# A change to a kernel

A Trainium2 kernel in raw Bass. Each change is traced through the code before it is run; then its result is given, and at the end why.

## The inputs

The reference program's inputs, by name, type and shape:

~~~text
x: float32 [32, 256, 128]
adj: float32 [32, 256, 256]
L0_gnn_w_se: float32 [3, 128]
L0_gnn_b_se: float32 [3]
L0_gnn_conv1_w: float32 [128, 128, 1]
L0_gnn_bn1_g: float32 [128]
L0_gnn_bn1_b: float32 [128]
L0_gnn_bn1_m: float32 [128]
L0_gnn_bn1_v: float32 [128]
L0_gnn_conv2_w: float32 [128, 128, 17]
L0_gnn_bn2_g: float32 [128]
L0_gnn_bn2_b: float32 [128]
L0_gnn_bn2_m: float32 [128]
L0_gnn_bn2_v: float32 [128]
L0_gnn_w_msg: float32 [128, 128]
L0_gnn_b_msg: float32 [128]
L0_gnn_w_ih: float32 [384, 256]
L0_gnn_b_ih: float32 [384]
L0_gnn_w_hh: float32 [384, 128]
L0_gnn_b_hh: float32 [384]
L0_ffn_gate_w: float32 [128, 16]
L0_ffn_gate_b: float32 [16]
L0_ffn_w1: float32 [16, 128, 256]
L0_ffn_w2: float32 [16, 128, 256]
L0_ffn_w3: float32 [16, 256, 128]
L1_gnn_W_t: float32 [128, 128]
L1_gnn_b_t: float32 [128]
L1_gnn_W_h: float32 [128, 128]
L1_gnn_theta: float32 [128, 128]
L1_ffn_gate_w: float32 [128, 8]
L1_ffn_gate_b: float32 [8]
L1_ffn_w1: float32 [8, 128, 512]
L1_ffn_b1: float32 [8, 512]
L1_ffn_w2: float32 [8, 512, 128]
L1_ffn_b2: float32 [8, 128]
L2_gnn_W_rel: float32 [128, 128]
L2_gnn_b_rel: float32 [128]
L2_gnn_W_root: float32 [128, 128]
L2_gnn_ln_gamma: float32 [128]
L2_gnn_ln_beta: float32 [128]
L2_ffn_W_fx: float32 [512, 128]
L2_ffn_b_fx: float32 [512]
L2_ffn_W_x: float32 [512, 128]
L2_ffn_b_x: float32 [512]
L2_ffn_W_slice: float32 [64, 64]
L2_ffn_b_slice: float32 [64]
L2_ffn_temperature: float32 [1, 8, 1, 1]
L2_ffn_hy_in_w: float32 [1168, 512]
L2_ffn_hy_conv_w: float32 [640, 3]
L2_ffn_hy_conv_b: float32 [640]
L2_ffn_hy_dt_bias: float32 [8]
L2_ffn_hy_A_log: float32 [8]
L2_ffn_hy_D: float32 [8]
L2_ffn_hy_fcD_w: float32 [8, 512]
L2_ffn_hy_norm_w: float32 [512]
L2_ffn_hy_out_w: float32 [512, 512]
L2_ffn_out_w: float32 [128, 512]
L2_ffn_out_b: float32 [128]
L3_gnn_Wq: float32 [128, 128]
L3_gnn_Wk: float32 [128, 128]
L3_gnn_Wv: float32 [128, 128]
L3_gnn_Wo: float32 [128, 128]
L3_gnn_bo: float32 [128]
L3_ffn_ln1_w: float32 [128]
L3_ffn_ln2_w: float32 [128]
L3_ffn_wq: float32 [128, 128]
L3_ffn_wk: float32 [64, 128]
L3_ffn_wv: float32 [64, 128]
L3_ffn_wo: float32 [128, 128]
L3_ffn_router_w: float32 [8, 128]
L3_ffn_w1: float32 [8, 341, 128]
L3_ffn_w2: float32 [8, 128, 341]
L3_ffn_w3: float32 [8, 341, 128]
~~~

## The kernel

This version passes the check below. Parts that the changes do not touch are left out, as marked.

~~~python
from contextlib import ExitStack
import numpy as np
import concourse.bass as bass
from concourse import mybir
F32 = mybir.dt.float32
F32R = mybir.dt.float32r
BF16 = mybir.dt.bfloat16
I32 = mybir.dt.int32
U32 = mybir.dt.uint32
ALU = mybir.AluOpType
ACT = mybir.ActivationFunctionType
AX = mybir.AxisListType
# ... lines 13 to 19 left out
TURNS = GRAPHS * NODES // TURN
# ... lines 21 to 85 left out
    for _ in range(4):
# ... lines 87 to 122 left out
def phase_gnn0(nc, c):
# ... lines 124 to 133 left out
    by_parity = "p (n two) -> p two n"
    with ExitStack() as ctx:
        def sb(name, shape):
            return ctx.enter_context(nc.sbuf_tensor("g0_" + name, shape, F32))
# ... lines 138 to 141 left out
        def sbr(name, shape):
            return ctx.enter_context(nc.sbuf_tensor("g0_" + name, shape, F32R))
# ... lines 144 to 164 left out
        hT_ps, hT_ready = sem("hT_ps"), sem("hT_ready")
# ... lines 166 to 182 left out
        route = Route(nc, c, "ffn0", c.moe, ctx, B[2], B[2], B[2])
        with nc.Block() as block:
# ... lines 185 to 215 left out
            def _(v):
# ... lines 217 to 264 left out
                def turn(t, par, first, last):
# ... lines 266 to 300 left out
                    if not first:
                        route.vector_shift(v, t - 1, 1 - par, before)
# ... lines 303 to 306 left out
                    halves = hT[par][:].rearrange(by_parity, two=2)
# ... lines 308 to 315 left out
                    v.scalar_tensor_tensor(q[:], B[1][:], scale2, beside[:].rearrange("p two n -> p (two n)"), ALU.mult, ALU.add).then_inc(xpre_ready, 1)
# ... lines 317 to 332 left out
                route.vector_shift(v, TURNS - 1, 1, TURNS)
# ... lines 334 to 339 left out
            def _(a):
                def evac_hT(t, par):
                    a.wait_ge(hT_ps, t + 1)
                    a.activation(hT[par][:], B[0][:], ACT.Copy).then_inc(hT_ready, 1)
# ... lines 344 to 348 left out
                def turn(t, par, first, last):
# ... lines 350 to 353 left out
                    rows = B[1][:].rearrange("p (g n two) -> p two g n", g=2, two=2)
                    for two in range(2):
                        ins = a.activation(c1[:, two, :, SIDE:SIDE + HALF], rows[:, two, :, :], ACT.Relu, bias=shift1, scale=scale1)
# ... lines 357 to 386 left out
                    a.activation(xconv[:].rearrange(by_parity, two=2), q[:].rearrange("p (two n) -> p two n", two=2), ACT.Relu, bias=shift2).then_inc(xconv_ready, 1)
# ... lines 388 to 399 left out
            def _(pe):
# ... lines 401 to 412 left out
                def turn(t, par, first, last):
                    hTp = hT[par]
                    pe.wait_ge(hT_ready, t + 1)
# ... lines 416 to 500 left out
MOE = {
    "ffn0": Experts(16, 256, 2, True),
    "ffn1": Experts(8, 512, 1, False, capacity=int(np.ceil(1.25 * TILES * P / 8))),
    "ffn3": Experts(8, 341, 2, True, eps=1e-9),
# ... lines 505 to 515 left out
LAYOUT["ffn3"] = Layout(ln2=(P, 1), **moe_fields(MOE["ffn3"]))
def phase_moe(nc, c, name):
    m, L = MOE[name], LAYOUT[name]
    w = {n: L.view(c.block[name], n) for n in L.at}
    r = c.moe
# ... lines 521 to 523 left out
def moe_state(nc, c, name, m, r, ctx):
    def sb(n, shape, dt=F32):
        return ctx.enter_context(nc.sbuf_tensor(f"{name}_{n}", shape, dt))
# ... lines 527 to 534 left out
class Route:
    def __init__(self, nc, c, name, r, ctx, rows_bank, logits_bank, rank_bank, in_phase=True, depth=2):
# ... lines 537 to 539 left out
        self.src = c.X1 if name == "ffn3" else c.X
# ... lines 541 to 543 left out
        def sb(n, shape, dt=F32):
            return ctx.enter_context(nc.sbuf_tensor(f"{name}_r_{n}", shape, dt))
# ... lines 546 to 559 left out
        (self.zeroed, self.filled, self.upto_ready, self.merged, self.squared, self.joined, self.rms, self.var_ready,
         self.rstd_ready, self.shift_ready, self.h_ready, self.hT_ps, self.hT_ready, self.logits_ps,
         self.logits_in, self.top_ready, self.shifted, self.first_eq, self.first_ready, self.hot_first, self.left_ready,
         self.second_top, self.second_eq, self.second_weighed, self.second_ready, self.hot_second, self.chosen_ready, self.exp_ready,
         self.den_ready, self.pair_sum, self.pair_eps, self.pair_inv, self.rank_ps, self.counted, self.used_ready,
         self.picked, self.slots_ready, self.inside_ready, self.kept_ready, self.routed) = (sem(n) for n in (
             "zeroed filled upto_ready merged squared joined rms var_ready "
             "rstd_ready shift_ready h_ready hT_ps hT_ready logits_ps "
             "logits_in top_ready shifted first_eq first_ready hot_first left_ready "
             "second_top second_eq second_weighed second_ready hot_second chosen_ready exp_ready "
             "den_ready pair_sum pair_eps pair_inv rank_ps counted used_ready "
             "picked slots_ready inside_ready kept_ready routed").split())
# ... lines 572 to 609 left out
    def vector_shift(self, v, t, par, now):
        m, w = self.m, self.w
        wait_past(v, self.scattered[par], 16 // self.depth * TT * m.top * (t - par))
        v.tensor_scalar(self.h[par][:, :, D], w["token"][:, ds(t * TT, TT)], 0.0, None, ALU.add)
        v.wait_ge(self.rstd_ready, now)
        v.scalar_tensor_tensor(self.shift[:], self.mean[:], -1.0, self.rstd[:], ALU.mult, ALU.mult).then_inc(self.shift_ready, 1)
    def vector_first(self, v, t, par, now):
        w = self.w
        v.wait_ge(self.logits_ps, now)
        if "gate_b" in w:
            v.tensor_tensor(self.left[:], self.of_tiles(self.logits_bank), self.experts_(w["gate_b"]), ALU.add).then_inc(self.logits_in, 1)
        else:
            v.tensor_scalar(self.left[:], self.of_tiles(self.logits_bank), 1.0, None, ALU.mult).then_inc(self.logits_in, 1)
        v.wait_ge(self.logits_in, now)
# ... lines 624 to 629 left out
        first = self.h[par][:, :, D + 1]
# ... lines 631 to 677 left out
    def vector_places(self, v, t, par, now):
# ... lines 679 to 683 left out
        v.tensor_tensor(self.places[:], places, self.hot[:], ALU.mult).then_inc(self.picked, 1)
        v.wait_ge(self.picked, now)
# ... lines 686 to 718 left out
        for par in range(self.depth):
            g.wait_ge(self.scattered[par], 16 * TT * self.m.top * (TURNS // self.depth))
    def scalar_rows(self, a, t, par, waited=False):
# ... lines 722 to 730 left out
    def scalar_hT(self, a, t):
        a.wait_ge(self.hT_ps, t + 1)
        wait_past(a, self.logits_ps, t)
        if "ln2" in self.w:
            a.activation(self.hT[:], self.rows_bank[:], ACT.Copy, scale=self.w["ln2"]).then_inc(self.hT_ready, 1)
        else:
            a.activation(self.hT[:], self.rows_bank[:], ACT.Copy).then_inc(self.hT_ready, 1)
    def scalar_exp(self, a, t):
        m = self.m
        if m.eps or m.top == 1:
            a.wait_ge(self.shifted, t + 1)
            ins = a.activation(self.probs[:], self.logits[:], ACT.Exp)
        if m.top > 1:
            a.wait_ge(self.second_top, t + 1)
            wait_past(a, self.routed, t)
            ins = a.activation(self.second[:], self.key[:], ACT.Exp)
        ins.then_inc(self.exp_ready, 1)
    def tensor_hT(self, pe, t, par):
        pe.wait_ge(self.h_ready, t + 1)
        wait_past(pe, self.hT_ready, t)
        if self.rows_bank is self.rank_bank:
            wait_past(pe, self.picked, t)
        elif self.rows_bank is self.logits_bank:
            wait_past(pe, self.logits_in, t)
# ... lines 755 to 757 left out
    def tensor_logits(self, pe, t):
        E = self.m.count
        pe.wait_ge(self.hT_ready, t + 1)
        wait_past(pe, self.picked if self.logits_bank is self.rank_bank else self.logits_in, t)
# ... lines 762 to 764 left out
    def tensor_rank(self, pe, t):
# ... lines 766 to 769 left out
        wait_past(pe, self.picked, t)
# ... lines 771 to 776 left out
def moe_table(nc, c, name, m, w, r):
    E, B = m.count, c.bank
    with ExitStack() as ctx:
        def sb(n, shape, dt=F32):
            return ctx.enter_context(nc.sbuf_tensor(f"{name}_t_{n}", shape, dt))
# ... lines 782 to 787 left out
        expert, number, first, limit, past, local = (sb(n, [P, 2]) for n in "expert number first limit past local".split())
# ... lines 789 to 859 left out
def moe_experts(nc, c, name, m, w, r):
    E, NCH, B = m.count, m.chunks, c.bank
    Q = 4
    QUADS = m.tiles // Q
# ... lines 864 to 868 left out
    with ExitStack() as ctx:
        def sb(n, shape, dt=F32):
            return ctx.enter_context(nc.sbuf_tensor(f"{name}_e_{n}", shape, dt))
# ... lines 872 to 903 left out
        with nc.Block() as block:
            @block.sync
            def _(sp):
# ... lines 907 to 915 left out
                every_turn(sp, load, QUADS)
            @block.gpsimd
            def _(g):
# ... lines 919 to 925 left out
                every_turn(g, scatter, QUADS)
                for par in range(2):
                    g.wait_ge(scattered[par], 16 * Q * (QUADS // 2))
            @block.vector
            def _(v):
# ... lines 931 to 980 left out
                every_turn(v, quad, QUADS)
                results(QUADS - 1, 1)
            @block.scalar
            def _(a):
# ... lines 985 to 1023 left out
                every_turn(a, quad, QUADS)
            @block.tensor
            def _(pe):
# ... lines 1027 to 1070 left out
                every_turn(pe, quad, QUADS)
                for k in range(LAG):
                    second_product(*unit_before(QUADS, 0, k, LAG))
def moe_combine(nc, c, name, m, w, r):
    ends = name == c.order[-1]
    with ExitStack() as ctx:
        def sb(n, shape, dt=F32):
            return ctx.enter_context(nc.sbuf_tensor(f"{name}_c_{n}", shape, dt))
# ... lines 1079 to 1140 left out
def phase_gnn1(nc, c):
# ... lines 1142 to 1146 left out
    with ExitStack() as ctx:
        def sb(n, shape, dt=F32):
            return ctx.enter_context(nc.sbuf_tensor(f"g1_{n}", shape, dt))
# ... lines 1150 to 1162 left out
        h_ready, hT_ps, hT_ready = sem("h_ready"), sem("hT_ps"), sem("hT_ready")
# ... lines 1164 to 1166 left out
        route = Route(nc, c, "ffn1", c.moe, ctx, B[4], B[4], B[6], depth=4)
        def routed(t):
            return not isinstance(t, int) or t >= 2
        with nc.Block() as block:
# ... lines 1171 to 1188 left out
            def _(v):
# ... lines 1190 to 1202 left out
                def turn(t, four, last):
# ... lines 1204 to 1208 left out
                    if not first:
                        route.vector_shift(v, t - 1, (four + 3) % 4, counted(v, t))
# ... lines 1211 to 1234 left out
                route.vector_shift(v, TURNS - 1, 3, TURNS)
# ... lines 1236 to 1241 left out
            def _(a):
# ... lines 1243 to 1248 left out
                def evac_hT(t, par):
                    a.wait_ge(hT_ps, t + 1)
                    a.activation(hT[par][:], B[0][:], ACT.Copy).then_inc(hT_ready, 1)
# ... lines 1252 to 1294 left out
            def _(pe):
                mm = pe.matmul
                def to_features(t):
                    pe.wait_ge(h_ready, t + 1)
                    wait_past(pe, hT_ready, t)
# ... lines 1300 to 1302 left out
                def front(t, par):
                    pe.wait_ge(hT_ready, t + 1)
# ... lines 1305 to 1340 left out
def phase_gnn2(nc, c):
# ... lines 1342 to 1347 left out
    with ExitStack() as ctx:
        def sb(n, shape, dt=F32):
            return ctx.enter_context(nc.sbuf_tensor(f"g2_{n}", shape, dt))
# ... lines 1351 to 1361 left out
        hT_ps, hT_ready, agg_ps, agg_ready = sem("hT_ps"), sem("hT_ready"), sem("agg_ps"), sem("agg_ready")
        conv_ps, biased, x_sum = sem("conv_ps"), sem("biased"), sem("x_sum")
        with nc.Block() as block:
# ... lines 1365 to 1402 left out
            def _(a):
# ... lines 1404 to 1418 left out
                def turn(t, par, first, last):
                    a.wait_ge(hT_ps, t + 1)
                    a.activation(hT[par][:], B[4 * par][:], ACT.Copy).then_inc(hT_ready, 1)
# ... lines 1422 to 1428 left out
            def _(pe):
                mm = pe.matmul
                def front(t, par):
                    pe.wait_ge(h_ready, t + 1)
                    wait_past(pe, hT_ready, t - 1)
# ... lines 1434 to 1443 left out
                def conv(t, par):
                    wait_past(pe, x_sum, t - 1)
                    pe.wait_ge(hT_ready, t + 1)
# ... lines 1447 to 1467 left out
def phase_ffn2(nc, c):
# ... lines 1469 to 1486 left out
    with ExitStack() as ctx:
        def sb(n, shape, dt=F32):
            return ctx.enter_context(nc.sbuf_tensor(f"f2_{n}", shape, dt))
# ... lines 1490 to 1518 left out
        (setup, filled, differ_ready, wx_ready, fused_ps, fused, a_exp, h_ready, hT_ps, hT_ready, ph_ps, ph_ready, lg_ps,
# ... lines 1520 to 1523 left out
         otT_ready, pm_ps, pm_ready, swT_ps, swT_ready, fin_ps, biased, x_sum) = (sem(n) for n in (
             "setup filled differ_ready wx_ready fused_ps fused a_exp h_ready hT_ps hT_ready ph_ps ph_ready lg_ps "
# ... lines 1526 to 1530 left out
        with nc.Block() as block:
# ... lines 1532 to 1707 left out
            def _(a):
                a.activation(neg_a[:], w["a_log"], ACT.Exp).then_inc(a_exp, 1)
                def evac_hT(t):
                    a.wait_ge(hT_ps, t + 1)
                    a.activation(hT[:], B[0][:], ACT.Copy).then_inc(hT_ready, 1)
# ... lines 1713 to 1789 left out
            def _(pe):
# ... lines 1791 to 1797 left out
                def lg_piece(t, k):
                    if k == 0:
                        pe.wait_ge(hT_ready, t + 1)
                    wait_past(pe, sw_ready, t * TT + k - 1)
                    mm(LG[k % 2][:], hT[:, k * P:(k + 1) * P], logit_w[:], start=True, stop=True).then_inc(lg_ps, 1)
                def swT_piece(t, par, k, pm_turns=None):
                    if k == 0:
                        pe.wait_ge(hT_ready, t + 2 if pm_turns is None else t + 1)
# ... lines 1806 to 1823 left out
                def tail_p(t, more):
                    pe.wait_ge(otT_ready, t + 1)
                    for g in range(2):
                        if g == 1:
                            pe.wait_ge(hT_ready, t + 3 if more else TURNS)
# ... lines 1829 to 1944 left out
def phase_gnn3(nc, c):
# ... lines 1946 to 1949 left out
    NH, VW, QUADS = 8, 32, 4
    MISC, T_BANK, PV, S = (B[0][:], (B[1][:], B[6][:]), B[7][:], [B[i][:] for i in range(2, 6)])
    with ExitStack() as ctx:
        def sb(n, shape, dt=F32):
            return ctx.enter_context(nc.sbuf_tensor(f"{name}_{n}", shape, dt))
# ... lines 1955 to 1967 left out
        (fill, h_ready, bo_added, hT_ps, hT_ready, q_ps, q_ready, k_ps, k_ready, v_ps, v_ready, sc_ps, low_ready, exp_ready,
         pt_ps, pt_ready, pv_ps, oe_ready, oT_ps, rsum_ready, on_ready, onT_ps, onT_ready, fin_ps, x_sum) = (sem(n) for n in (
             "fill h_ready bo_added hT_ps hT_ready q_ps q_ready k_ps k_ready v_ps v_ready sc_ps low_ready exp_ready "
             "pt_ps pt_ready pv_ps oe_ready oT_ps rsum_ready on_ready onT_ps onT_ready fin_ps x_sum").split())
        def quad_before(t, par, q, first, do):
            if q > 0:
                do(t, par, q - 1)
            elif not first:
                do(t - 1, 1 - par, QUADS - 1)
        with nc.Block() as block:
            @block.sync
            def _(sp):
                def load(t, par, first, last):
                    if not first:
                        wait_past(sp, pt_ready, (t - 1) * 4 * QUADS)
# ... lines 1983 to 1994 left out
            def _(v):
# ... lines 1996 to 2000 left out
                def scores_low(t, q):
                    n = t * QUADS + q
                    v.wait_ge(sc_ps, n + 1)
                    for j in range(4):
                        v.tensor_reduce(low[q % 2][:, j, :], S[j].rearrange("p (q k) -> p q k", q=2), AX.X, ALU.min).then_inc(low_ready, 1)
                def evac_T(t, par, q, units):
                    n = t * QUADS + q
                    g = q // 2
                    if q == 0 and units[0] == 0:
                        v.wait_ge(adj_ready[par], 8 * (t - par) + 16)
                    if units[0] == 0:
                        wait_past(v, pv_ps, n - 1)
                    for j in units:
                        v.wait_ge(pt_ps, 4 * n + j + 1)
                        v.scalar_tensor_tensor(probT[q % 2][:, j, :, :], adj[par][:, 2 * g:2 * g + 2, :], 1e-6,
                                               T_BANK[j % 2].rearrange("p (k q) -> p k q", k=2), ALU.add, ALU.mult).then_inc(pt_ready, 1)
                def evac_hT(t):
                    v.wait_ge(hT_ps, t + 1)
                    wait_past(v, v_ps, t)
                    v.tensor_copy(hT[:], MISC).then_inc(hT_ready, 1)
                def norm_o(t, parity):
                    v.wait_ge(oT_ps, 2 * t + parity + 1)
                    part = MISC.rearrange("p (k i d) -> p k i d", k=TT, d=32)
                    v.reciprocal(rsum[:, parity, :, :], part[:, :, :, HD_G]).then_inc(rsum_ready, 1)
                    v.wait_ge(rsum_ready, 2 * t + parity + 1)
                    v.tensor_tensor(on[:].rearrange("p k (i d) -> p k i d", d=HD_G)[:, :, parity::2, :],
                                    part[:, :, :, 0:HD_G],
                                    rsum[:, parity, :, :, None].broadcast_to([P, TT, 4, HD_G]), ALU.mult).then_inc(on_ready, 1)
                def new_rows(t):
                    v.wait_ge(fin_ps, t + 1)
                    v.wait_ge(bo_added, t + 1)
                    rows_ = ds(t * TT, TT)
                    then(v, v.tensor_tensor(c.X[:, rows_, :], tiles4(MISC), c.X[:, rows_, :], ALU.add), x_sum, t + 1)
                    for k in range(TT):
                        at = ds(t * TT + k, 1)
                        v.bn_stats(c.ST[:, at, :], c.X[:, at, :])
                def tail(t, q):
                    if q in (1, 2):
                        norm_o(t, q - 1)
                    if q == 3:
                        new_rows(t)
                evac_hT(0)
                def turn(t, par, first, last):
                    for q in range(QUADS):
                        scores_low(t, q)
                        quad_before(t, par, q, first, lambda *at: evac_T(*at, (0, 1)))
# ... lines 2047 to 2050 left out
                        quad_before(t, par, q, first, lambda *at: evac_T(*at, (2, 3)))
                every_turn(v, turn)
                evac_T(TURNS - 1, 1, QUADS - 1, (0, 1, 2, 3))
                for q in range(QUADS):
                    tail(TURNS - 1, q)
            @block.scalar
            def _(a):
# ... lines 2058 to 2062 left out
                def evac_k(t, par):
                    a.wait_ge(k_ps, t + 1)
                    a.activation(kT[par][:], MISC, ACT.Copy).then_inc(k_ready, 1)
# ... lines 2066 to 2069 left out
                def exp(t, q):
                    n = t * QUADS + q
                    wait_past(a, pt_ps, 4 * (n - 1))
                    for j in range(4):
                        a.wait_ge(low_ready, 4 * n + j + 1)
                        for qt in range(2):
                            ins = a.activation(prob[q % 2][:, j, qt, :], S[j][:, qt * NODES:qt * NODES + NODES], ACT.Exp,
                                               bias=low[q % 2][:, j, qt:qt + 1], scale=-1.0)
                        ins.then_inc(exp_ready, 1)
                def evac_o(t, par, q):
                    n = t * QUADS + q
                    g, parity = q // 2, q % 2
                    a.wait_ge(pv_ps, n + 1)
                    if g == 0:
                        wait_past(a, oT_ps, 2 * t - 1 + parity)
                    a.activation(oe[parity][:, g * NODES:(g + 1) * NODES], PV[:, 0:NODES], ACT.Copy).then_inc(oe_ready, 1)
                def evac_onT(t):
                    a.wait_ge(onT_ps, t + 1)
                    a.activation(onT[:], MISC, ACT.Copy).then_inc(onT_ready, 1)
# ... lines 2089 to 2102 left out
                def turn(t, par, first, last):
                    for q in range(QUADS):
                        exp(t, q)
                        if q >= 2:
                            evac_o(t, par, q - 2)
                        elif not first:
                            evac_o(t - 1, 1 - par, q + 2)
# ... lines 2110 to 2116 left out
                        if q == 2 and not first:
                            evac_onT(t - 1)
# ... lines 2119 to 2121 left out
                evac_o(TURNS - 1, 1, 2)
                evac_o(TURNS - 1, 1, 3)
                evac_onT(TURNS - 1)
            @block.tensor
            def _(pe):
# ... lines 2127 to 2133 left out
                def q_proj(t):
                    pe.wait_ge(hT_ready, t + 1)
# ... lines 2136 to 2140 left out
                def v_proj(t):
                    pe.wait_ge(k_ready, t + 1)
# ... lines 2143 to 2146 left out
                def scores(t, par, q):
                    n = t * QUADS + q
                    g, parity = q // 2, q % 2
                    if q == 0:
                        pe.wait_ge(q_ready, t + 1)
                        pe.wait_ge(k_ready, t + 1)
# ... lines 2153 to 2160 left out
                def turn_T(t, par, q, units):
                    n = t * QUADS + q
# ... lines 2163 to 2170 left out
                def product_v(t, par, q):
                    n = t * QUADS + q
                    g, parity = q // 2, q % 2
                    pe.wait_ge(pt_ready, 4 * n + 4)
                    if q == 0:
                        pe.wait_ge(v_ready, t + 1)
                    wait_past(pe, oe_ready, n)
                    for kt in range(2):
                        for j in range(4):
                            ins = mm(PV[32 * j:32 * j + 32, 0:NODES], vv[par][:, 2 * g + kt, 2 * j + parity, :],
                                     probT[q % 2][:, j, kt, :], start=(kt == 0), stop=(kt == 1), skip_group_check=True)
                    ins.then_inc(pv_ps, 1)
                def outputs_T(t, parity, end=0):
                    pe.wait_ge(oe_ready, t * QUADS + 3 + parity)
                    if parity == 0 and end == 2:
                        pe.wait_ge(x_sum, t)
                    elif parity == 0 and end == 1:
# ... lines 2188 to 2190 left out
                    elif end:
                        pe.wait_ge(on_ready, 2 * t + 1)
                    else:
                        pe.wait_ge(k_ready, t + 3)
# ... lines 2195 to 2197 left out
                def tokens_T(t):
                    pe.wait_ge(on_ready, 2 * t + 2)
                    for k in range(TT):
                        ins = pe.transpose(MISC[:, k * P:(k + 1) * P], on[:, k, :], c.ident[:])
                    ins.then_inc(onT_ps, 1)
                def final(t):
                    pe.wait_ge(onT_ready, t + 1)
                    for k in range(TT):
                        ins = mm(MISC[:, k * P:(k + 1) * P], onT[:, k * P:(k + 1) * P], w["wo"], start=True, stop=True)
                    ins.then_inc(fin_ps, 1)
# ... lines 2208 to 2212 left out
                def turn(t, par, first, last):
                    for q in range(QUADS):
# ... lines 2215 to 2217 left out
                        if not first:
                            if q in (1, 2):
                                outputs_T(t - 1, q - 1, 1 if last else 0)
                            if q == 3:
                                final(t - 1)
                        quad_before(t, par, q, first, lambda *at: turn_T(*at, (0, 1)))
                        if q >= 2:
                            product_v(t, par, q - 2)
                        elif not first:
                            product_v(t - 1, 1 - par, q + 2)
# ... lines 2228 to 2235 left out
                        if q == 2 and not first:
                            tokens_T(t - 1)
                every_turn(pe, turn)
                turn_T(TURNS - 1, 1, QUADS - 1, (0, 1, 2, 3))
                product_v(TURNS - 1, 1, 2)
                product_v(TURNS - 1, 1, 3)
                outputs_T(TURNS - 1, 0, 2)
                outputs_T(TURNS - 1, 1, 2)
                tokens_T(TURNS - 1)
                final(TURNS - 1)
def phase_att3(nc, c):
    name = "att3"
    L, W = LAYOUT[name], c.block[name]
    w = {n: L.view(W, n) for n in L.at}
    NH, QUADS = 4, 2
    M0, M1, T_BANK, PV = c.bank[0][:], c.bank[1][:], c.bank[6][:], c.bank[7][:]
    S = [c.bank[i][:] for i in range(2, 6)]
# ... lines 2253 to 2259 stand in the diff
        def sem(n):
            return c.sem(f"{name}_{n}")
        h, hT = sb("h", [P, TT, D]), sb("hT", [P, TURN])
        qT = [sb(f"qT{i}", [P, TURN]) for i in range(2)]
        kT = [sb(f"kT{i}", [P, TURN]) for i in range(2)]
        vv = [sb(f"v{i}", [P, TT, NH, HD_A]) for i in range(2)]
        low = [sb(f"low{i}", [P, 4, 2]) for i in range(2)]
        prob = [sb(f"prob{i}", [P, 4, WIDTH]) for i in range(2)]
        probT = [sb(f"probT{i}", [P, 4, WIDTH]) for i in range(2)]
        sums, rsum = [sb(f"sums{i}", [P, TT, NH]) for i in range(2)], sb("rsum", [P, TT, NH])
        oe, on, onT, t1 = sb("oe", [P, TURN]), sb("on", [P, TT, D]), sb("onT", [P, TURN]), sb("t1", [P, TURN])
        mean_sq, rs2, scale2, shift2 = (sb(n, [P, TILES]) for n in ("mean_sq", "rs2", "scale2", "shift2"))
        far16, ident16 = sb("far16", [P, P], BF16), sb("ident16", [P, P], BF16)
        (once, square_ready, rs2_ready, rows_scaled, h_ready, hT_ps, hT_ready, q_ps, q_ready, k_ps, k_ready, v_ps, v_ready,
         rope, sc_ps, low_ready, exp_ready, pt_ps, pt_ready, pv_ps, oe_ready, oT_ps, rsum_ready, on_ready, onT_ps, onT_ready,
         fin_ps, x1_ready, x_sum) = (sem(n) for n in (
             "once square_ready rs2_ready rows_scaled h_ready hT_ps hT_ready q_ps q_ready k_ps k_ready v_ps v_ready "
             "rope sc_ps low_ready exp_ready pt_ps pt_ready pv_ps oe_ready oT_ps rsum_ready on_ready onT_ps onT_ready "
             "fin_ps x1_ready x_sum").split())
        route = Route(nc, c, "ffn3", c.moe, ctx, M1, M1, M1)
        def quad_before(t, par, q, first, do):
            if q > 0:
                do(t, par, q - 1)
            elif not first:
                do(t - 1, 1 - par, QUADS - 1)
        def since(t, turns):
            return not (isinstance(t, int) and t < turns)
        with nc.Block() as block:
            @block.gpsimd
            def _(g):
# ... lines 2290 to 2292 left out
                def turn(t, par, first, last):
                    if since(t, 2):
                        route.pool_rstd(g, t - 2)
                    if since(t, 3):
# ... lines 2297 to 2304 left out
            def _(v):
# ... lines 2306 to 2319 left out
                def rope_into(t, n, ps, scale, out):
                    v.wait_ge(ps, t + 1)
                    def two(ap):
                        return ap.rearrange("p (g n) -> p g n", g=2)
                    wide = [w[x][:, None, :].broadcast_to([P, 2, NODES]) for x in ("cos", "sin")]
                    v.scalar_tensor_tensor(two(t1[:]), two(M0), scale, wide[0], ALU.mult, ALU.mult)
                    then(v, v.scalar_tensor_tensor(two(M1), two(M1), scale, wide[1], ALU.mult, ALU.mult), rope, n + 1)
                    return v.tensor_tensor(out, M1, t1[:], ALU.add)
                def rope_q(t, par):
                    rope_into(t, t * 2, q_ps, -HD_A ** -0.5, qT[par][:]).then_inc(q_ready, 1)
                def rope_k(t, par):
                    rope_into(t, t * 2 + 1, k_ps, 1.0, kT[par][:]).then_inc(k_ready, 1)
                def scores_low(t, q):
                    n = t * QUADS + q
                    v.wait_ge(sc_ps, n + 1)
                    for j in range(4):
                        for qt, (c0, keys) in enumerate(SPAN):
                            ins = v.tensor_reduce(low[q][:, j, qt:qt + 1], S[j][:, c0:c0 + keys], AX.X, ALU.min)
                        ins.then_inc(low_ready, 1)
                def evac_T(t, par, q, j):
                    n = t * QUADS + q
                    if (1 - q, j) in ACT_T:
                        return
                    v.wait_ge(pt_ps, 4 * n + j + 1)
                    wait_past(v, pv_ps, n - 1)
                    v.tensor_copy(probT[q][:, j, :], T_BANK[:, 0:WIDTH]).then_inc(pt_ready, 1)
                def norm_o(t, par):
                    v.wait_ge(oT_ps, t + 1)
                    v.reciprocal(rsum[:], sums[par][:]).then_inc(rsum_ready, 1)
                    v.wait_ge(rsum_ready, t + 1)
                    v.tensor_tensor(on[:].rearrange("p k (i d) -> p k i d", d=HD_A), M1.rearrange("p (k i d) -> p k i d", k=TT, d=HD_A),
                                    rsum[:, :, :, None].broadcast_to([P, TT, NH, HD_A]), ALU.mult).then_inc(on_ready, 1)
                def new_rows(t):
                    v.wait_ge(fin_ps, t + 1)
                    v.wait_ge(x1_ready, t + 1)
                    rows_ = ds(t * TT, TT)
                    then(v, v.tensor_tensor(c.X1[:, rows_, :], tiles4(M0), c.X1[:, rows_, :], ALU.add), x_sum, t + 1)
                    v.tensor_tensor(c.X[:, rows_, :], c.X[:, rows_, :], c.X1[:, rows_, :], ALU.add)
                    for k in range(TT):
                        at = ds(t * TT + k, 1)
                        ins = v.bn_stats(c.ST[:, at, :], c.X1[:, at, :])
                    ins.then_inc(route.rows_in, 1)
                rope_q(0, 0)
                rope_k(0, 0)
                def turn(t, par, first, last):
# ... lines 2365 to 2402 stand in the diff
                norm_o(TURNS - 1, 1)
                new_rows(TURNS - 1)
                route.vector_second(v, TURNS - 3, TURNS - 2)
                route.vector_chosen(v, TURNS - 3, TURNS - 2)
                route.vector_places(v, TURNS - 3, 1, TURNS - 2)
                route.vector_gates(v, TURNS - 3, TURNS - 2)
                for t in (TURNS - 2, TURNS - 1):
                    route.vector_stats(v, t, t + 1)
                    route.vector_shift(v, t, t % 2, t + 1)
# ... lines 2412 to 2417 left out
            def _(a):
# ... lines 2419 to 2429 left out
                def evac_hT(t):
                    a.wait_ge(hT_ps, t + 1)
                    wait_past(a, v_ps, t)
                    a.activation(hT[:], M0, ACT.Copy, scale=w["ln1"]).then_inc(hT_ready, 1)
# ... lines 2434 to 2436 left out
                def exp(t, par, q, j):
                    n = t * QUADS + q
                    a.wait_ge(low_ready, 4 * n + j + 1)
                    wait_past(a, pt_ps, 4 * (n - 2) + j + 1)
                    for qt, (c0, keys) in enumerate(SPAN):
                        ins = a.activation(prob[q][:, j, c0:c0 + keys], S[j][:, c0:c0 + keys], ACT.Exp,
                                           bias=low[q][:, j, qt:qt + 1], scale=-1.0,
                                           accum_out=sums[par][:, 2 * q + qt, j:j + 1])
                    ins.then_inc(exp_ready, 1)
                def evac_T(t, par, q, j):
                    n = t * QUADS + q
                    a.wait_ge(pt_ps, 4 * n + j + 1)
                    wait_past(a, pv_ps, n - 1)
                    a.activation(probT[q][:, j, :], T_BANK[:, 0:WIDTH], ACT.Copy).then_inc(pt_ready, 1)
                def evac_o(t, q):
                    a.wait_ge(pv_ps, t * QUADS + q + 1)
                    if q == 0:
                        wait_past(a, oT_ps, t)
                    a.activation(oe[:, q * NODES:(q + 1) * NODES], PV[:, 0:NODES], ACT.Copy).then_inc(oe_ready, 1)
                def evac_onT(t):
                    a.wait_ge(onT_ps, t + 1)
                    a.activation(onT[:], M0, ACT.Copy).then_inc(onT_ready, 1)
                a.wait_ge(rows_scaled, 1)
                rows_h(0)
                evac_hT(0)
                evac_v(0, 0)
                rows_h(1)
                rows_x1(0)
                def turn(t, par, first, last):
# ... lines 2466 to 2504 stand in the diff
                route.scalar_exp(a, TURNS - 3)
                for t in (TURNS - 2, TURNS - 1):
                    route.scalar_rows(a, t, t % 2)
                    route.scalar_hT(a, t)
                    route.scalar_exp(a, t)
            @block.tensor
            def _(pe):
                mm = pe.matmul
                def to_features(t):
                    pe.wait_ge(h_ready, t + 1)
                    wait_past(pe, v_ready, t)
                    wait_past(pe, x_sum, t - 2)
                    for k in range(TT):
                        ins = pe.transpose(M0[:, k * P:(k + 1) * P], h[:, k, :], c.ident[:])
                    ins.then_inc(hT_ps, 1)
                def q_proj(t):
                    pe.wait_ge(hT_ready, t + 1)
                    wait_past(pe, k_ready, t)
                    if since(t, 4):
                        pe.wait_ge(route.logits_in, t - 3)
                    wait_past(pe, on_ready, t - 2)
                    mm(M0, w["wq"], hT[:], start=True, stop=True)
                    mm(M1, w["wq_rot"], hT[:], start=True, stop=True).then_inc(q_ps, 1)
                def k_proj(t):
                    pe.wait_ge(q_ready, t + 1)
                    mm(M0, w["wk"], hT[:], start=True, stop=True)
                    mm(M1, w["wk_rot"], hT[:], start=True, stop=True).then_inc(k_ps, 1)
                def v_proj(t):
                    pe.wait_ge(k_ready, t + 1)
                    for k in range(TT):
                        ins = mm(M0[:, k * P:(k + 1) * P], hT[:, k * P:(k + 1) * P], w["wv"], start=True, stop=True)
                    ins.then_inc(v_ps, 1)
                def scores(t, par, q):
                    n = t * QUADS + q
                    if q == 0:
                        pe.wait_ge(q_ready, t + 1)
                        pe.wait_ge(k_ready, t + 1)
# ... lines 2542 to 2552 left out
                def turn_T(t, par, q, j):
                    n = t * QUADS + q
                    pe.wait_ge(exp_ready, 4 * n + j + 1)
                    wait_past(pe, pt_ready, 4 * n + j)
                    for qt, kt, col in BLOCKS:
                        src = SPAN[qt][0] + kt * P
                        ins = pe.transpose(T_BANK[:, col:col + P], prob[q][:, j, src:src + P], c.ident[:])
                    ins.then_inc(pt_ps, 1)
                def product_v(t, par, q):
                    n = t * QUADS + q
                    pe.wait_ge(pt_ready, 4 * n + 4)
                    if q == 0:
                        pe.wait_ge(v_ready, t + 1)
                    wait_past(pe, oe_ready, n)
                    for kt in range(2):
                        for j in range(4):
                            cols, src = (slice(0, NODES), probT[q][:, j, 0:NODES]) if kt == 0 else (slice(P, NODES), probT[q][:, j, NODES:WIDTH])
                            ins = mm(PV[32 * j:32 * j + 32, cols], vv[par][:, 2 * q + kt, j, :], src,
                                     start=(kt == 0), stop=(kt == 1), skip_group_check=True)
                    ins.then_inc(pv_ps, 1)
                def outputs_T(t, end=False):
                    pe.wait_ge(oe_ready, (t + 1) * QUADS)
                    if end:
                        pe.wait_ge(route.logits_in, t - 1)
                    else:
                        pe.wait_ge(k_ready, t + 3)
                    if since(t, 2):
                        pe.wait_ge(route.picked, t - 1 if not end else TURNS - 3)
                    for k in range(TT):
                        ins = pe.transpose(M1[:, k * P:(k + 1) * P], oe[:, k * P:(k + 1) * P], c.ident[:])
                    ins.then_inc(oT_ps, 1)
                def tokens_T(t, end=False):
                    pe.wait_ge(on_ready, t + 1)
                    if end:
                        pe.wait_ge(x_sum, t)
                    else:
                        pe.wait_ge(v_ready, t + 3)
                    for k in range(TT):
                        ins = pe.transpose(M0[:, k * P:(k + 1) * P], on[:, k, :], c.ident[:])
                    ins.then_inc(onT_ps, 1)
                def final(t):
                    pe.wait_ge(onT_ready, t + 1)
                    for k in range(TT):
                        ins = mm(M0[:, k * P:(k + 1) * P], onT[:, k * P:(k + 1) * P], w["wo"], start=True, stop=True)
                    ins.then_inc(fin_ps, 1)
                to_features(0)
                q_proj(0)
                k_proj(0)
                v_proj(0)
                pe.wait_ge(once, 1)
# ... lines 2603 to 2645 stand in the diff
                product_v(TURNS - 1, 1, 0)
                product_v(TURNS - 1, 1, 1)
                outputs_T(TURNS - 1, True)
                tokens_T(TURNS - 1, True)
                final(TURNS - 1)
                route.tensor_rank(pe, TURNS - 3)
                for t in (TURNS - 2, TURNS - 1):
                    route.tensor_hT(pe, t, t % 2)
                    route.tensor_logits(pe, t)
                    route.tensor_rank(pe, t)
PHASES = {"gnn0": phase_gnn0, "gnn1": phase_gnn1, "gnn2": phase_gnn2,
          "ffn2": phase_ffn2,
          "gnn3": phase_gnn3, "att3": phase_att3}
PHASES.update({n: (lambda nc, c, n=n: phase_moe(nc, c, n)) for n in MOE})
def program(nc, dram, order):
    with ExitStack() as ctx:
        c = Core()
        c.order, c.dram = order, dram
        c.adjT, c.adj = (dram[n].rearrange("(t k p) n -> t p k n", p=P, k=4) for n in ("adjT", "adj"))
        def sb(name, shape, dt=F32):
            return ctx.enter_context(nc.sbuf_tensor(name, shape, dt))
        c.sem = lambda name: ctx.enter_context(nc.semaphore(name))
# ... lines 2668 to 2683 left out
        c.bank = [ctx.enter_context(nc.psum_tensor(f"bank{i}", [P, 512], F32)) for i in range(8)]
# ... lines 2685 to 2716 left out
        for k, name in enumerate(order):
            if name == "att3":
                c.X1 = sb("X1", [P, TILES, D])
            c.src = c.X1 if name == "ffn3" else c.X
            nxt = order[k + 1] if k + 1 < len(order) else None
            if nxt in MOE:
                c.moe, c.moe_memory = Core(), ExitStack()
                moe_state(nc, c, nxt, MOE[nxt], c.moe, c.moe_memory)
# ... lines 2725 to 2750 left out
def layout_arrays(inp):
# ... lines 2752 to 2756 left out
    out["gnn0"] = dict(
        conv1=a["conv1_w"][:, :, 0].T, conv2=a["conv2_w"].transpose(1, 2, 0), w_se=a["w_se"].T, b_se=a["b_se"],
        bn=np.stack([a[f"bn{l}_{k}"] for l in (1, 2) for k in "gbmv"], 1), w_msg=a["w_msg"].T, b_msg=rows(a["b_msg"]),
        w_ih=a["w_ih"].reshape(3, D, 2, D).transpose(3, 2, 0, 1), w_hh=a["w_hh"].reshape(3, D, D).transpose(2, 0, 1),
        b_ih=a["b_ih"].reshape(3, D).T, b_hh=a["b_hh"].reshape(3, D).T)
    for name, prefix in (("ffn0", "L0_ffn_"), ("ffn1", "L1_ffn_")):
        a, m = of(prefix), MOE[name]
        first = np.concatenate([a["w1"], a["w2"]], 2) if m.gated else a["w1"]
# ... lines 2765 to 2774 left out
    for k in range(2):
        diagonal[k * SL:(k + 1) * SL, k * SL:(k + 1) * SL] = a["W_slice"].T
# ... lines 2777 to 2781 left out
    out["ffn2"] = dict(
        w_fx=a["W_fx"].T, b_fx=rows(a["b_fx"]), w_x=chunks(a["W_x"]), b_x=a["b_x"].reshape(KC, P).T, w_slice=diagonal,
        b_slice=rows(np.tile(a["b_slice"], HEADS2)), temp=rows(a["temperature"]), in_w=chunks(a["hy_in_w"].T),
        conv_x=chunks(conv[:IN2]), convb_x=cb[:IN2].reshape(KC, P).T,
        conv_bc=conv[IN2:].reshape(2, NS2, TAPS2).transpose(1, 0, 2), convb_bc=cb[IN2:].reshape(2, NS2).T,
        dt_bias=rows(np.tile(a["hy_dt_bias"], 2)), a_log=rows(np.tile(a["hy_A_log"], 2)), skip=rows(a["hy_D"]),
        fcd=chunks(a["hy_fcD_w"].T), norm_w=rows(a["hy_norm_w"]), hy_out=chunks(a["hy_out_w"].T),
        out_w=chunks(a["out_w"].T), out_b=rows(a["out_b"]),
# ... lines 2790 to 2793 left out
    out["gnn3"] = dict(wq=a["Wq"].T, wk=a["Wk"].T, wv=a["Wv"].T, qmask=head * np.float32(-HD_G ** -0.5), wo=a["Wo"].T,
# ... lines 2795 to 2803 left out
    out["att3"] = dict(
        ln1=a["ln1_w"], wq=a["wq"].T, wq_rot=a["wq"].T[:, turned], wk=a["wk"].T[:, kv], wk_rot=a["wk"].T[:, kv[turned]],
        wv=a["wv"].T[:, kv], cos=np.cos(angle), sin=np.sin(angle) * np.where(d < HD_A // 2, -1, 1)[:, None],
        far=far, wo=a["wo"].T)
    m = MOE["ffn3"]
    second = np.zeros((m.count, 3 * P, D), np.float32)
    second[:, 0:m.hidden] = a["w2"].transpose(0, 2, 1)
    first = np.zeros((D, m.count, 2, m.padded), np.float32)
    for k, part in enumerate((a["w1"], a["w3"])):
        first[:, :, k, 0:m.hidden] = part.transpose(2, 0, 1)
    out["ffn3"] = dict(ln2=a["ln2_w"], gate_w=a["router_w"].T, w1=first,
                       w3=second.reshape(m.count, m.chunks, P, D).transpose(2, 0, 1, 3), **moe_numbers(m))
    return {n: LAYOUT[n].pack(out[n]) for n in out}
ORDER = ["gnn0", "ffn0", "gnn1", "ffn1", "gnn2", "ffn2", "gnn3", "att3", "ffn3"]
# ... lines 2818 to 2831 left out
~~~

## The check

Each version is built for the chip and then run in the instruction-level simulator with its race detector on. The run must end, and the outputs must be finite and agree with the reference within bounds. A version can fail by a data race, a semaphore race, a deadlock, NaN or inf, wrong values, a read of memory that it has not written, or a refusal by the build. The simulator fills memory that was never written with NaN and refuses most reads of bytes that still belong to an earlier tile.

## Change 1, to the kernel above

~~~diff
--- before.py
+++ after.py
@@ -2253,7 +2253,7 @@
     SPAN = [(0, 128), (128, 256)]
     BLOCKS = [(0, 0, 0), (1, 0, 128), (1, 1, 256)]
     WIDTH = 384
-    ACT_T = ((0, 1), (0, 3))
+    ACT_T = ((0, 2), (1, 2))
     with ExitStack() as ctx:
         def sb(n, shape, dt=F32):
             return ctx.enter_context(nc.sbuf_tensor(f"{name}_{n}", shape, dt))
@@ -2365,38 +2365,35 @@
                     two, three = counted(v, t - 1), counted(v, t - 2)
                     def T(q, j):
                         quad_before(t, par, q, first, lambda *at: evac_T(*at, j))
-                    scores_low(t, 0)
                     T(0, 0)
                     if since(t, 2):
                         route.vector_stats(v, t - 2, two)
+                    scores_low(t, 0)
+                    T(0, 1)
+                    if since(t, 2):
+                        route.vector_shift(v, t - 2, par, two)
+                    if not last:
+                        rope_q(t + 1, 1 - par)
+                    T(0, 3)
                     if since(t, 3):
                         route.vector_second(v, t - 3, three)
-                    T(0, 1)
                     if not last:
-                        rope_q(t + 1, 1 - par)
-                    T(0, 2)
+                        rope_k(t + 1, 1 - par)
+                    T(1, 0)
                     if since(t, 3):
                         route.vector_chosen(v, t - 3, three)
-                    if since(t, 2):
-                        route.vector_shift(v, t - 2, par, two)
-                    T(0, 3)
-                    if not last:
-                        rope_k(t + 1, 1 - par)
                     scores_low(t, 1)
-                    T(1, 0)
+                    T(1, 1)
+                    if not first:
+                        norm_o(t - 1, 1 - par)
                     if since(t, 3):
                         route.vector_places(v, t - 3, 1 - par, three)
-                    T(1, 1)
-                    if not first:
-                        norm_o(t - 1, 1 - par)
-                    T(1, 2)
-                    if since(t, 3):
                         route.vector_gates(v, t - 3, three)
                     T(1, 3)
+                    if not first:
+                        new_rows(t - 1)
                     if since(t, 2):
                         route.vector_first(v, t - 2, par, two)
-                    if not first:
-                        new_rows(t - 1)
                 every_turn(v, turn, begin=3)
                 for j in range(4):
                     evac_T(TURNS - 1, 1, 1, j)
@@ -2466,39 +2463,38 @@
                     def T(q, j):
                         if (q, j) in ACT_T:
                             quad_before(t, par, q, first, lambda *at: evac_T(*at, j))
-                    if not first:
-                        evac_o(t - 1, 0)
-                    exp(t, par, 0, 0)
                     if not last:
                         evac_hT(t + 1)
-                    T(0, 1)
+                    exp(t, par, 0, 0)
                     exp(t, par, 0, 1)
                     exp(t, par, 0, 2)
-                    T(0, 3)
+                    T(0, 2)
                     exp(t, par, 0, 3)
-                    if since(t, 3):
-                        route.scalar_exp(a, t - 3)
+                    if not first:
+                        evac_o(t - 1, 0)
                     if since(t, 2):
                         route.scalar_rows(a, t - 2, par)
                     if not (isinstance(t, int) and t >= TURNS - 2):
                         rows_h(t + 2)
+                    if since(t, 3):
+                        route.scalar_exp(a, t - 3)
                     if not first:
                         evac_o(t - 1, 1)
-                    exp(t, par, 1, 0)
                     if not last:
                         evac_v(t + 1, 1 - par)
+                    exp(t, par, 1, 0)
                     exp(t, par, 1, 1)
+                    T(1, 2)
                     exp(t, par, 1, 2)
+                    if not first:
+                        evac_onT(t - 1)
                     if since(t, 2):
                         route.scalar_hT(a, t - 2)
                     exp(t, par, 1, 3)
-                    if not first:
-                        evac_onT(t - 1)
                     if not last:
                         rows_x1(t + 1)
                 every_turn(a, turn, begin=3)
-                for _, j in ACT_T:
-                    evac_T(TURNS - 1, 1, 1, j)
+                evac_T(TURNS - 1, 1, 1, 2)
                 evac_o(TURNS - 1, 0)
                 evac_o(TURNS - 1, 1)
                 evac_onT(TURNS - 1)
@@ -2603,43 +2599,43 @@
                 def turn(t, par, first, last):
                     def T(q, j):
                         quad_before(t, par, q, first, lambda *at: turn_T(*at, j))
+                    T(0, 0)
                     scores(t, par, 0)
-                    if not first:
-                        product_v(t - 1, 1 - par, 0)
                     if not last:
                         to_features(t + 1)
-                    T(0, 0)
                     T(0, 1)
                     if not last:
                         q_proj(t + 1)
                     T(0, 2)
+                    if not first:
+                        product_v(t - 1, 1 - par, 0)
                     T(0, 3)
                     if not last:
                         k_proj(t + 1)
                     scores(t, par, 1)
+                    T(1, 0)
                     if not first:
                         product_v(t - 1, 1 - par, 1)
                     if not last:
                         v_proj(t + 1)
-                    T(1, 0)
+                    T(1, 1)
                     if since(t, 3):
                         if not last:
                             pe.wait_ge(k_ready, t + 2)
                         route.tensor_rank(pe, t - 3)
                     if not first:
                         outputs_T(t - 1, last)
-                    T(1, 1)
                     T(1, 2)
+                    if not first:
+                        tokens_T(t - 1, last)
                     if since(t, 2):
                         pe.wait_ge(on_ready, t)
                         route.tensor_hT(pe, t - 2, par)
-                    if not first:
-                        tokens_T(t - 1, last)
                     T(1, 3)
+                    if not first:
+                        final(t - 1)
                     if since(t, 2):
                         route.tensor_logits(pe, t - 2)
-                    if not first:
-                        final(t - 1)
                 every_turn(pe, turn, begin=3)
                 for j in range(4):
                     turn_T(TURNS - 1, 1, 1, j)
~~~

### Trace

1. The diff, in order.
   - `ACT_T` becomes ((0,2),(1,2)): which engine copies T_BANK into `probT`.
   - Vector turn: `scores_low(t, 0)`, shift, second, both ropes, `norm_o`, places, `new_rows` and `vector_first` move. This touches M0, M1, S, `picked`, `on_ready`, `x_sum` and `logits_in`.
   - Scalar turn: `evac_hT`, `evac_o`, `scalar_exp`, `evac_v`, `evac_onT` and the T slots move. The tail is one `evac_T(TURNS - 1, 1, 1, 2)`.
   - Tensor turn: T(0,0), `product_v`, `tokens_T`, `final` and the `tensor_hT`/`tensor_logits` order move. This touches M0, M1, T_BANK and PV.

2. Is each T_BANK unit evacuated exactly once? Slot T(0,j) runs quad 1 of t-1, and T(1,j) runs quad 0 of t. Vector's test `(1 - q, j) in ACT_T` skips quad 1 j=2 and quad 0 j=2. Vector's slots are j=0,1,3 in both halves, and Scalar's are (0,2) and (1,2). In the tail Vector loops j=0..3 and skips 2, and Scalar does `evac_T(TURNS - 1, 1, 1, 2)`. That makes four increments of `pt_ready` per quad.

3. Can two engines' `pt_ready` increments be confused? `turn_T` has `wait_past(pe, pt_ready, 4 * n + j)` before it writes unit j, and each copy waits `pt_ps, 4 * n + j + 1`. So unit j+1 is not produced until copy j has completed. The increments are serial, and the T_BANK write and read are ordered by the same pair.

4. Tensor, first half of a middle turn t=5. T(0,0) needs `exp_ready` for quad 9, issued by Scalar in turn 4. `scores(5, ., 0)` needs `q_ready` 6 and `k_ready` 6, both from turn 4's ropes; its S-bank waits are left out. `to_features(6)` then feeds `evac_hT(6)`, now Scalar's first instruction. It waits `hT_ps` 7 and `v_ps` 6, neither depending on a later Scalar instruction of turn 5. `q_proj(6)` needs `logits_in` 3, raised by `vector_first(2)` in turn 4, and `on_ready` 4, raised by `norm_o(3)` in turn 4. No cycle appears among these printed waits.

5. Tensor, second half: T(1,0), `product_v(t-1, ., 1)`, `v_proj`, T(1,1), rank(t-3), `outputs_T(t-1)`, T(1,2), `tokens_T`. In `outputs_T(t')` the non-final branch waits `pe.wait_ge(route.picked, t - 1 if not end else TURNS - 3)` when `since(t, 2)`. With t'=t-1 that is `picked` ≥ t-2. What raises it to t-2?

6. `vector_places` has `.then_inc(self.picked, 1)` and then `v.wait_ge(self.picked, now)`. In turn t it is called for t-3 with `three = counted(v, t - 2)`, so its own increment is the one that reaches t-2. One call per turn from t=3 gives `picked` = 1 after turn 3. `outputs_T(2)` in turn 3 therefore needs turn 3's places.

7. Where does Vector issue it now? The new order is T(1,1), `norm_o(t - 1, 1 - par)`, `vector_places(t - 3)`. `norm_o(t')` begins `v.wait_ge(oT_ps, t + 1)`, so for t'=2 it needs `oT_ps` ≥ 3. That third increment is the end of `outputs_T(2)`. Tensor holds `outputs_T(2)` at `picked` ≥ 1, while Vector holds at `oT_ps` ≥ 3 with places(0) behind it in the same program stream. Neither can move. Previously places preceded T(1,1) and `norm_o`, so the wait was satisfiable.

8. Do the peeled turns escape? For turns 0 to 2, `outputs_T` runs for at most t'=1, where `since(1, 2)` is false, so no `picked` wait is met. At turn 3 `since` is true, both for an integer and for a loop value. Every other printed increment of `picked` is a later `vector_places`. Both waits are on separate in-order streams, so timing does not help.

9. Remaining places. `tensor_hT(t-2)` still follows `wait_ge(on_ready, t)`, so M1 is read by `norm_o` before it is overwritten. `tokens_T(t-1)` waits `on_ready` t and `v_ready` t+2, and Scalar's `evac_v(t+1)` stands before T(1,2). `evac_onT(t-1)` after T(1,2) matches `tokens_T` after T(1,2). `final` before `tensor_logits` uses M0, the other bank. The next `to_features(t+2)` waits `x_sum` t, raised by `new_rows(t-1)`. Shift before second concerns `h[par]` column D and `shift`; the body of second is left out, so nothing is claimed there.

10. Weighing: the printed waits give a certain two-engine cycle at turn 3, between `oT_ps` and `picked`. No data race or wrong value is established in turns 0 to 2. The forecast is that Vector and Tensor stop for ever in att3's first turn that has route work for t-3.

Verdict before the run: it deadlocks (chance of passing: 3 in 100).

### Result

The version deadlocked.

~~~text
DeadlockException: Deadlock detected!
simulate(): machine quiescent with 15 timeline(s) still parked — deadlock:
  Core 0: DVE waits for PE, PE waits for DVE.
  The program has branches, so an instruction said to be still to come may never run.
  Core 0: DVE is stuck at I-20534 (Reciprocal, kernel.py:2348): att3_oT_ps (Sem222) is 2 and must be >= 3. PE I-22922 (Matmult, kernel.py:2578) would add 1, but comes 3 instructions after I-22919, where PE is stuck; 5 more instructions would add to it.
  Core 0: PE is stuck at I-22919 (Matmult, kernel.py:2578): ffn3_r_picked (Sem178) is 0 and must be >= 1. DVE I-20540 (TensorTensor, kernel.py:684) would add 1, but comes 4 instructions after I-20534, where DVE is stuck; 7 more instructions would add to it.
  Core 0: PL is stuck at I-20003 (EventSemaphore, just before kernel.py:716): ffn3_r_
~~~

## Trying a fix

Step 7 found this. DVE's Reciprocal at line 2348 is norm_o(2), with att3_oT_ps at 2 of 3; PE at line 2578 is outputs_T(2), with ffn3_r_picked at 0 of 1. Line 684 is places(0), queued behind norm_o. The PL line is cut off. Places must precede norm_o.

~~~diff
--- before.py
+++ after.py
@@ -2385,8 +2385,9 @@
                     scores_low(t, 1)
                     T(1, 1)
+                    if since(t, 3):
+                        route.vector_places(v, t - 3, 1 - par, three)
                     if not first:
                         norm_o(t - 1, 1 - par)
                     if since(t, 3):
-                        route.vector_places(v, t - 3, 1 - par, three)
                         route.vector_gates(v, t - 3, three)
                     T(1, 3)
~~~

Tensor issues T(1,1), tensor_rank and then outputs_T; Vector now follows with T(1,1), vector_places and norm_o, so picked rises before the M1 transposes need it. Gates stay behind norm_o, and no increment count or allocation changes. The same order serves the last turn, where picked must reach TURNS - 3. The remaining risk is a wait in the left-out bodies of second, chosen or gates, or a second fault in the other moved slots; the printed waits show none. Chance of passing: 86 in 100.

The patched version passed the check.

The pass bears out the cycle and the reorder that removes it; the patched version was not run on a chip. The patch cures the fault, keeps the `picked` wait and gives up only the change's `norm_o`-before-places order. In turn `TURNS - 1` the call of places for `TURNS - 4` is the one that raises `picked` to `TURNS - 3`, so the last turn needs the patched order as well. In the tail, `outputs_T(TURNS - 1, True)` waits for that same count, which the last turn has already reached, so the `norm_o(TURNS - 1, 1)` that stands first there needs no mending.

## Why change 1 failed

The deciding rule comes from the code: two in-order streams stop for ever when each wait's only producer stands behind the other wait. The `picked` wait was no surplus, since `Route(..., M1, M1, M1)` puts the rank in M1, which `outputs_T` overwrites. Before the change, places stood ahead of `norm_o`, and that protected these lines. A chip would hang too (not run), and the Trainium skill's page on debugging hangs lists unsatisfiable semaphore waits as a cause.

The trace in hindsight. The forecast of the deadlock was right. Steps 5 to 8 decided it, and they hold. Step 8's exemption of turns 0 to 2 agrees with the run, since `outputs_T(0)` and `outputs_T(1)` had completed. Step 2's unit count also stands: three Vector copies and one Scalar copy per quad.

Step 4 left the S-bank waits open, and step 9 left the body of `vector_second` open. The deadlock proved nothing about either for later turns. The patched version keeps the other moved slots and passed, so the check found no second fault behind the first.

To carry over. When a schedule change moves a consumer wait ahead of another call on one engine, check whether the producer it waits for is itself held, directly or through further waits, by a semaphore which that overtaken call raises, starting at the first turn where the `since` guards switch on. If the guard protects a shared PSUM bank, keep it and order the calls so that each producer can run before the wait that needs it; the guard may go only where something else keeps the old data in the bank until it has been read.
